# A change to a kernel

A Trainium2 kernel in raw Bass. Each change is traced through the code before it is run; then its result is given, and at the end why.

## The inputs

From the reference program:

~~~python
kernel_name = 'mk_dlrm_tower_d1_rec_r8_f91a1b'
~~~

The reference program's inputs, by name, type and shape:

~~~text
dense_ctx: float32 [2048, 16]
ids: int32 [2048, 39]
tbl_0: float32 [1000, 16]
tbl_1: float32 [1000, 16]
tbl_2: float32 [125000, 16]
tbl_3: float32 [12500, 16]
tbl_4: float32 [12500, 16]
tbl_5: float32 [1000, 16]
tbl_6: float32 [125000, 16]
tbl_7: float32 [12500, 16]
tbl_8: float32 [125000, 16]
tbl_9: float32 [12500, 16]
tbl_10: float32 [1000, 16]
tbl_11: float32 [1250, 16]
tbl_12: float32 [125000, 16]
tbl_13: float32 [125000, 16]
tbl_14: float32 [1000, 16]
tbl_15: float32 [12500, 16]
tbl_16: float32 [125000, 16]
tbl_17: float32 [1000, 16]
tbl_18: float32 [1250, 16]
tbl_19: float32 [1250, 16]
tbl_20: float32 [125000, 16]
tbl_21: float32 [125000, 16]
tbl_22: float32 [12500, 16]
tbl_23: float32 [12500, 16]
tbl_24: float32 [1000, 16]
tbl_25: float32 [1000, 16]
tbl_26: float32 [125000, 16]
tbl_27: float32 [1250, 16]
tbl_28: float32 [125000, 16]
tbl_29: float32 [125000, 16]
tbl_30: float32 [12500, 16]
tbl_31: float32 [12500, 16]
tbl_32: float32 [1000, 16]
tbl_33: float32 [125000, 16]
tbl_34: float32 [1000, 16]
tbl_35: float32 [125000, 16]
tbl_36: float32 [12500, 16]
tbl_37: float32 [1000, 16]
tbl_38: float32 [12500, 16]
W_top1: float32 [272, 512]
b_top1: float32 [512]
W_top2: float32 [512, 256]
b_top2: float32 [256]
W_top3: float32 [256, 1]
L0_rec_W0: float32 [128, 1521]
L0_rec_W1: float32 [128, 4992]
~~~

## The kernel

This version passes the check below. Lines that stand in the diff are not repeated here, as marked.

~~~python
import numpy as np
import concourse.bass as bass
from concourse import mybir
from contextlib import ExitStack
F = 39
D = 16
B = 2048
H = 128
SHIFTS = (F + 1) // 2
PER_TILE = 3
KT = -(-SHIFTS // PER_TILE)
ROWS = PER_TILE * F
TB = 128
TILES = B // TB
CB = 32
COLS = CB * D
CPT = TB // CB
TPI = 2
CPI = CPT * TPI
# ... lines 20 to 38 stand in the diff
    with ctx:
        def sb(name, shape, dt=f32):
            return ctx.enter_context(nc.sbuf_tensor(name, shape, dt))
        def ps(name, shape, dt=f32):
# ... lines 43 to 55 stand in the diff
        wt2 = sb("wt2", [128, M1, H2])
        wt3 = sb("wt3", [128, M2])
        bias1 = sb("bias1", [128, M1])
        bias2 = sb("bias2", [128, M2])
# ... lines 60 to 94 stand in the diff
        e3_in_ps = sem("e3_in_ps")
# ... lines 96 to 113 stand in the diff
        h2_ready = sem("h2_ready")
        y_in_ps = sem("y_in_ps")
        y_ready = sem("y_ready")
        y_stored = sem("y_stored")
# ... lines 118 to 129 stand in the diff
            sp.dma_start(wt1_dense[:, :], w_top1[2 * H:2 * H + D, :]).then_inc(mlp_loaded, 16)
            sp.dma_start(wt2[:, :, :], w_top2.rearrange("(k p) n -> p k n", p=128)).then_inc(mlp_loaded, 16)
            sp.dma_start(wt3[:, :], w_top3).then_inc(mlp_loaded, 16)
            sp.dma_start(bias1[:, :], b_top1).then_inc(mlp_loaded, 16)
            sp.dma_start(bias2[:, :], b_top2).then_inc(mlp_loaded, 16)
            with sp.Fori(1, ITERS) as it:
# ... lines 136 to 144 stand in the diff
                for slot in range(TPI):
                    pool.wait_ge(ids_loaded[slot], it * 16 + 16)
                    after(pool, split_done, (it - 1) * TPI + slot + 1)
                    pool.sem_inc(tiles_begun, 1)
                    for f in range(F):
                        nc.gpsimd.indirect_dma_start(
                            out=e_rows[slot][:, f * D:(f + 1) * D], out_offset=None, in_=tables[f],
                            in_offset=bass.IndirectOffsetOnAxis(ap=ids_sb[slot][:, f:f + 1], axis=0),
                        ).then_inc(gathered[slot], 16)
            body(0)
            with pool.Fori(1, ITERS) as it:
# ... lines 156 to 422 stand in the diff
    nc = _bacc.Bacc("TRN2", target_bir_lowering=False, num_devices=1)
    arrays, aps = {}, {}
    given = {name: np.ascontiguousarray(inputs[name]) for name in _INS}
    given.update(_constants())
    w0 = given["L0_rec_W0"].reshape(H, F, F)
    j = np.tile(np.arange(F), KT * PER_TILE)
    k = (j + np.repeat(np.arange(KT * PER_TILE), F)) % F
    both = np.stack([w0[:, j, k], w0[:, k, j]])
    given["L0_rec_W0"] = np.ascontiguousarray(both.reshape(2, H, KT, ROWS).transpose(3, 0, 2, 1))
    given["L0_rec_W1"] = np.ascontiguousarray(given["L0_rec_W1"].reshape(H, H, F).transpose(1, 2, 0))
    given["dense_ctx"] = np.ascontiguousarray(given["dense_ctx"].T)
    for name in ("b_top1", "b_top2", "W_top3"):
        given[name] = np.ascontiguousarray(given[name].reshape(-1, 128).T)
    for name, a in given.items():
        arrays[f"in_{name}_dram"] = a
        aps[name] = nc.dram_tensor(f"in_{name}_dram", a.shape, mybir.dt.from_np(a.dtype), kind="ExternalInput").ap()
    out = nc.dram_tensor("out_0_dram", (B, 1), mybir.dt.float32, kind="ExternalOutput").ap()
    cin_tower(nc, aps["dense_ctx"], aps["ids"], [aps[f"tbl_{f}"] for f in range(F)], aps["W_top1"], aps["b_top1"],
              aps["W_top2"], aps["b_top2"], aps["W_top3"], aps["L0_rec_W0"], aps["L0_rec_W1"],
              aps["select"], aps["pair_mask"], aps["identity"], out)
    r = _run(nc, [arrays], core_ids=[0])
    return r.results[0]["out_0_dram"]
~~~

## The check

Each version is built for the chip and then run in the instruction-level simulator with its race detector on. The run must end, and the outputs must be finite and agree with the reference within bounds. A version can fail by a data race, a semaphore race, a deadlock, NaN or inf, wrong values, a read of memory that it has not written, or a refusal by the build. The simulator fills memory that was never written with NaN and refuses most reads of bytes that still belong to an earlier tile. The race detector takes semaphore waits and drains, with what follows from them, as order. Queue order serves between TensorE's matmuls and transposes, except in the row-tile case below; on another engine it does not order a compute instruction's write after an earlier compute instruction's read, whatever the distance. It also counts as data races, when nothing orders them, two engines on one PSUM bank and 32-partition quadrant, reads included; two matmuls from different row tiles of one tiling mode into one bank and quadrant; and two Pool instructions in which different Q7 cores both read or both write the same 16 partitions, the cores being counted from each operand's start partition. A wait on an engine's compute instruction covers its earlier compute instructions. Most reads of SBUF or PSUM bytes last written under another tensor's name are refused, padding included.

## Change 1, to the kernel above

~~~diff
--- before.py
+++ after.py
@@ -20,19 +20,30 @@
 NB = TB * TPI
 ITERS = B // NB
 Q = COLS // 128
+RG = 4
 FO = F + 1
+ET = 4
+DPB = D // ET
 H1, H2 = 512, 256
 M1, M2 = H1 // 128, H2 // 128
-PRING = 4
+RING = 4
+GROUPS = 5
+PER_GROUP = -(-F // GROUPS)
 def after(engine, semaphore, value):
     if isinstance(value, int) and value <= 0:
         return
     engine.wait_ge(semaphore, value)
 def rows_of(k):
     return min(PER_TILE, SHIFTS - k * PER_TILE) * F
+def group_fields(n):
+    return range(n * PER_GROUP, min((n + 1) * PER_GROUP, F))
+def chunk_after(it, c):
+    return (it, c + 1) if c + 1 < CPI else (it + 1, 0)
+def chunk_before(it, c):
+    return (it, c - 1) if c else (it - 1, CPI - 1)
 def cin_tower(nc, dense_t, ids, tables, w_top1, b_top1, w_top2, b_top2, w_top3, w0, w1,
               select, pair_mask, identity, out):
-    f32, bf16, i32 = mybir.dt.float32, mybir.dt.bfloat16, mybir.dt.int32
+    f32, f32r, i32 = mybir.dt.float32, mybir.dt.float32r, mybir.dt.int32
     ALU = mybir.AluOpType
     ACT = mybir.ActivationFunctionType
     ctx = ExitStack()
@@ -43,13 +54,12 @@
             return ctx.enter_context(nc.psum_tensor(name, shape, dt))
         def sem(name):
             return ctx.enter_context(nc.semaphore(name))
-        select_f = sb("select_f", [ROWS, ROWS + SHIFTS * F])
-        select_b = sb("select_b", [ROWS, ROWS + SHIFTS * F], bf16)
+        SELECTED = ROWS + SHIFTS * F + 2 * FO
+        select_r = sb("select_r", [2 * F, SELECTED], f32r)
         mask = sb("mask", [128, 2])
         ident = sb("ident", [128, 128])
-        ident_b = sb("ident_b", [128, 128], bf16)
-        w0_both = sb("w0_both", [ROWS, 2, KT, H])
-        w0T = sb("w0T", [ROWS, KT, H])
+        w0_hi = sb("w0_hi", [ROWS, KT, H], f32r)
+        w0_lo = sb("w0_lo", [ROWS, KT, H], f32r)
         w1T = sb("w1T", [H, F, H])
         wt1_cin = sb("wt1_cin", [128, 2, H1])
         wt1_dense = sb("wt1_dense", [D, H1])
@@ -60,35 +70,42 @@
         denseT = sb("denseT", [D, B])
         ids_sb = [sb(f"ids_sb{n}", [128, F], i32) for n in range(2)]
         e_rows = [sb(f"e_rows{n}", [128, F * D]) for n in range(2)]
-        e_rest = sb("e_rest", [128, D, F])
-        e_parts = [sb(f"e_parts{n}", [128, D, 3, F], bf16) for n in range(2)]
-        eT = [sb(f"eT{n}", [ROWS, TB, D], bf16) for n in range(2)]
+        e_parts = sb("e_parts", [128, D, 2, F])
+        eT = [sb(f"eT{n}", [2 * F, TB, D], f32r) for n in range(2)]
         e3 = [sb(f"e3_{n}", [ROWS, COLS]) for n in range(2)]
-        products = sb("products", [ROWS, PRING, COLS])
+        products = sb("products", [ROWS, RING, COLS])
+        product_hi = sb("product_hi", [ROWS, RING, COLS], f32r)
+        product_lo = sb("product_lo", [ROWS, RING, COLS], f32r)
         x1 = sb("x1", [H, COLS])
-        x1T = sb("x1T", [128, Q, H])
-        e_diag = sb("e_diag", [128, Q, 2, FO])
-        G = sb("G", [H, FO, NB])
+        x1T_hi = sb("x1T_hi", [128, Q, H], f32r)
+        x1T_lo = sb("x1T_lo", [128, Q, H], f32r)
+        e_diag = sb("e_diag", [128, 2, Q, 2, FO], f32r)
+        G = sb("G", [H, FO, 2 * NB])
+        staging = G[:, :, :].rearrange("p f b -> p (f b)")
+        w0_both = staging[0:ROWS, 0:2 * KT * H].rearrange("p (a k h) -> p a k h", a=2, k=KT)
+        w0_sum = w0_both[:, 0, :, :]
+        select_f = staging[0:2 * F, 2 * KT * H:2 * KT * H + SELECTED]
         z2 = sb("z2", [H, NB])
-        dense_now = sb("dense_now", [D, NB])
         h1 = sb("h1", [128, M1, NB])
         h2 = sb("h2", [128, M2, NB])
-        y = sb("y", [1, B])
+        y = sb("y", [1, NB])
         rep_ps = [ps(f"rep_ps{n}", [128, COLS]) for n in range(2)]
         x1_ps = ps("x1_ps", [H, COLS])
         aux_ps = ps("aux_ps", [128, 512])
-        g_ps = [ps(f"g_ps{n}", [128, 512]) for n in range(4)]
+        g_ps = [ps(f"g_ps{n}", [128, 512]) for n in range(RG)]
         consts_loaded = sem("consts_loaded")
         w0_loaded = sem("w0_loaded")
         w1_loaded = sem("w1_loaded")
         dense_loaded = sem("dense_loaded")
         mlp_loaded = sem("mlp_loaded")
-        consts_cast = sem("consts_cast")
-        w0_summed = sem("w0_summed")
+        select_ready = sem("select_ready")
+        diag_initialised = sem("diag_initialised")
+        w0_step = sem("w0_step")
+        w0_split = sem("w0_split")
         ids_loaded = [sem(f"ids_loaded{n}") for n in range(2)]
         gathered = [sem(f"gathered{n}") for n in range(2)]
         tiles_begun = sem("tiles_begun")
-        split_step = sem("split_step")
+        e_hi_ready = sem("e_hi_ready")
         split_done = sem("split_done")
         eT_in_ps = sem("eT_in_ps")
         eT_ready = sem("eT_ready")
@@ -96,18 +113,19 @@
         e3_ready = sem("e3_ready")
         rep_in_ps = sem("rep_in_ps")
         product_ready = sem("product_ready")
+        hi_ready = sem("hi_ready")
+        lo_ready = sem("lo_ready")
         x1_in_ps = sem("x1_in_ps")
         x1_ready = sem("x1_ready")
         e_in_ps = sem("e_in_ps")
         e_diag_ready = sem("e_diag_ready")
         x1T_in_ps = sem("x1T_in_ps")
-        x1T_ready = sem("x1T_ready")
+        x1T_hi_ready = sem("x1T_hi_ready")
+        x1T_lo_ready = sem("x1T_lo_ready")
         g_in_ps = sem("g_in_ps")
-        g_ready_act = sem("g_ready_act")
-        g_ready_dve = sem("g_ready_dve")
+        g_ready = sem("g_ready")
         z2_in_ps = sem("z2_in_ps")
         z2_ready = sem("z2_ready")
-        dense_ready = sem("dense_ready")
         h1_in_ps = sem("h1_in_ps")
         h1_ready = sem("h1_ready")
         h2_in_ps = sem("h2_in_ps")
@@ -118,12 +136,12 @@
         block = ctx.enter_context(nc.Block())
         @block.sync
         def _(sp):
-            sp.dma_start(ids_sb[0][:, :], ids[0:TB, :]).then_inc(ids_loaded[0], 16)
-            sp.dma_start(ids_sb[1][:, :], ids[TB:2 * TB, :]).then_inc(ids_loaded[1], 16)
+            for slot in range(TPI):
+                sp.dma_start(ids_sb[slot][:, :], ids[slot * TB:(slot + 1) * TB, :]).then_inc(ids_loaded[slot], 16)
             sp.dma_start(ident[:, :], identity).then_inc(consts_loaded, 16)
-            sp.dma_start(select_f[:, :], select).then_inc(consts_loaded, 16)
+            sp.dma_start(select_f, select).then_inc(consts_loaded, 16)
             sp.dma_start(mask[:, :], pair_mask).then_inc(consts_loaded, 16)
-            sp.dma_start(w0_both[:, :, :, :], w0).then_inc(w0_loaded, 16)
+            sp.dma_start(w0_both, w0).then_inc(w0_loaded, 16)
             sp.dma_start(denseT[:, :], dense_t).then_inc(dense_loaded, 16)
             sp.dma_start(w1T[:, :, :], w1).then_inc(w1_loaded, 16)
             sp.dma_start(wt1_cin[:, :, :], w_top1[0:2 * H, :].rearrange("(k p) n -> p k n", p=128)).then_inc(mlp_loaded, 16)
@@ -136,9 +154,7 @@
                 for slot in range(TPI):
                     sp.wait_ge(gathered[slot], it * (16 * F))
                     sp.dma_start(ids_sb[slot][:, :], ids[bass.ds(it * NB + slot * TB, TB), :]).then_inc(ids_loaded[slot], 16)
-            sp.wait_ge(y_ready, ITERS)
-            sp.dma_start(out.rearrange("b o -> o b"), y[:, :]).then_inc(y_stored, 16)
-            sp.wait_ge(y_stored, 16)
+            sp.wait_ge(y_stored, 16 * ITERS)
         @block.gpsimd
         def _(pool):
             def body(it):
@@ -156,267 +172,378 @@
                 body(it)
         @block.tensor
         def _(pe):
-            pe.wait_ge(consts_cast, 2)
-            pe.wait_ge(w0_summed, 2)
-            pe.wait_ge(w1_loaded, 16)
-            pe.wait_ge(mlp_loaded, 6 * 16)
             def columns(c):
                 return eT[c // CPT][:, :, :].rearrange("r b d -> r (b d)")[:, c % CPT * COLS:(c % CPT + 1) * COLS]
-            def transpose_e(it, slot):
-                pe.wait_ge(split_done, it * TPI + slot + 1)
-                for half in range(2):
-                    if half == 0:
-                        after(pe, x1T_ready, it * CPI + (0 if slot == 0 else 2))
-                    else:
-                        pe.wait_ge(eT_ready, it * 2 * TPI + slot * 2 + 1)
-                    halves = aux_ps[:, :].bitcast(bf16).rearrange("r (d b) -> r d b", b=TB)
-                    for d in range(D // 2):
-                        last = nc.tensor.transpose(halves[0:ROWS, d, :], e_parts[slot][:, half * 8 + d, :, :].rearrange("b q f -> b (q f)"), ident_b[:, :])
+            def transpose_e(t, batches, banks):
+                pe.wait_ge(split_done, t + 1)
+                for n, bank in zip(batches, banks):
+                    if n > bank:
+                        pe.wait_ge(eT_ready, t * ET + 1)
+                    for m in range(DPB):
+                        last = nc.tensor.transpose(g_ps[bank][0:2 * F, m * TB:(m + 1) * TB],
+                                                   e_parts[:, n * DPB + m, :, :].rearrange("b q f -> b (q f)"), ident[:, :])
                     last.then_inc(eT_in_ps, 1)
             def replicate_e3(it, c):
                 g = it * CPI + c
-                after(pe, product_ready, (g - 1) * KT + KT - 1)
-                nc.tensor.matmul(rep_ps[0][0:ROWS, :], select_b[:, 0:ROWS], columns(c), start=True, stop=True).then_inc(e3_in_ps, 1)
+                if c % CPT == 0:
+                    pe.wait_ge(eT_ready, (it * TPI + c // CPT + 1) * ET)
+                after(pe, product_ready, g * KT - 1)
+                nc.tensor.matmul(rep_ps[0][0:ROWS, :], select_r[:, 0:ROWS], columns(c), start=True, stop=True).then_inc(e3_in_ps, 1)
             def replicate(it, c, k):
                 g = it * CPI + c
                 if k == 1:
                     pe.wait_ge(e3_ready, g + 1)
                 else:
-                    after(pe, product_ready, g * KT + k - 1 if k else g * KT)
+                    after(pe, product_ready, g * KT + max(k - 1, 0))
                 rows = rows_of(k)
-                nc.tensor.matmul(rep_ps[(k + 1) % 2][0:rows, :], select_b[:, ROWS + k * ROWS:ROWS + k * ROWS + rows],
+                nc.tensor.matmul(rep_ps[(k + 1) % 2][0:rows, :], select_r[:, ROWS + k * ROWS:ROWS + k * ROWS + rows],
                                  columns(c), start=True, stop=True).then_inc(rep_in_ps, 1)
-            def tail_e(it, c):
-                g = it * CPI + c
-                if c == 0:
-                    pe.wait_ge(eT_ready, it * 2 * TPI + 2)
-                elif c == 2:
-                    pe.wait_ge(eT_ready, it * 2 * TPI + 4)
-                else:
-                    after(pe, x1T_ready, g)
+            def contract(it, c, k):
+                g = it * CPI + c
+                if k == 0:
+                    after(pe, x1_ready, g)
+                pe.wait_ge(hi_ready, g * KT + k + 1)
+                rows, slot = rows_of(k), (c * KT + k) % RING
+                nc.tensor.matmul(x1_ps[:, :], w0_hi[0:rows, k, :], product_hi[0:rows, slot, :], start=(k == 0), stop=False)
+                nc.tensor.matmul(x1_ps[:, :], w0_lo[0:rows, k, :], product_hi[0:rows, slot, :], start=False, stop=False)
+                pe.wait_ge(lo_ready, g * KT + k + 1)
+                last = nc.tensor.matmul(x1_ps[:, :], w0_hi[0:rows, k, :], product_lo[0:rows, slot, :],
+                                        start=False, stop=(k == KT - 1))
+                if k == KT - 1:
+                    last.then_inc(x1_in_ps, 1)
+            def spread_e(it, c):
+                after(pe, x1T_lo_ready, it * CPI + c)
                 for q in range(Q):
-                    last = nc.tensor.matmul(aux_ps[:, q * FO:q * FO + F], columns(c)[:, q * 128:(q + 1) * 128],
-                                            select_b[:, 0:F], start=True, stop=True)
+                    last = nc.tensor.matmul(aux_ps[:, q * 2 * FO:(q + 1) * 2 * FO], columns(c)[:, q * 128:(q + 1) * 128],
+                                            select_r[:, ROWS + SHIFTS * F:SELECTED], start=True, stop=True)
                 last.then_inc(e_in_ps, 1)
-            def tail_x1T(it, c):
-                g = it * CPI + c
-                pe.wait_ge(e_diag_ready, g + 1)
+            def transpose_x1(it, c):
+                g = it * CPI + c
                 pe.wait_ge(x1_ready, g + 1)
+                pe.wait_ge(e_diag_ready, 2 * (g + 1))
                 for q in range(Q):
                     last = nc.tensor.transpose(aux_ps[:, q * 128:(q + 1) * 128], x1[:, q * 128:(q + 1) * 128], ident[:, :])
                 last.then_inc(x1T_in_ps, 1)
-            def tail_g(it, c):
-                g = it * CPI + c
-                pe.wait_ge(x1T_ready, g + 1)
-                after(pe, g_ready_act, 2 * g)
-                after(pe, g_ready_dve, 2 * g)
-                if c == 0:
-                    after(pe, y_ready, it)
+            def make_g(it, c):
+                g = it * CPI + c
+                pe.wait_ge(x1T_hi_ready, g + 1)
+                pe.wait_ge(x1T_lo_ready, g + 1)
+                after(pe, g_ready, RG * g)
                 for q in range(Q):
-                    for r in range(4):
-                        last = nc.tensor.matmul(g_ps[r][:, q * 2 * FO:(q + 1) * 2 * FO], x1T[32 * r:32 * (r + 1), q, :],
-                                                e_diag[32 * r:32 * (r + 1), q, :, :].rearrange("p b f -> p (b f)"),
-                                                start=True, stop=True)
+                    for part, (x, e) in enumerate(((x1T_hi, 0), (x1T_hi, 1), (x1T_lo, 0))):
+                        for r in range(RG):
+                            rr = slice(32 * r, 32 * (r + 1))
+                            last = nc.tensor.matmul(g_ps[r][:, q * 2 * FO:(q + 1) * 2 * FO], x[rr, q, :],
+                                                    e_diag[rr, e, q, :, :].rearrange("p b f -> p (b f)"),
+                                                    start=(part == 0), stop=(part == 2))
                 last.then_inc(g_in_ps, 1)
-            def chunk(it, c):
-                g = it * CPI + c
-                if c == 0:
-                    transpose_e(it, 0)
-                    pe.wait_ge(eT_ready, it * 2 * TPI + 2)
-                    replicate_e3(it, 0)
-                    replicate(it, 0, 0)
-                    replicate(it, 0, 1)
-                for k in range(KT):
-                    if k + 2 < KT:
-                        replicate(it, c, k + 2)
-                    elif k + 2 == KT and c + 1 < CPI:
-                        if c + 1 == CPT:
-                            pe.wait_ge(eT_ready, it * 2 * TPI + 4)
-                        replicate_e3(it, c + 1)
-                    elif c + 1 < CPI:
-                        replicate(it, c + 1, 0)
-                    if k == 0:
-                        after(pe, x1_ready, g)
-                    pe.wait_ge(product_ready, g * KT + k + 1)
-                    rows = rows_of(k)
-                    last = nc.tensor.matmul(x1_ps[:, :], w0T[0:rows, k, :], products[0:rows, (c * KT + k) % PRING, :],
-                                            start=(k == 0), stop=(k == KT - 1))
-                    if k == 0 and c > 0:
-                        tail_e(it, c - 1)
-                    if k == 2 and c > 0:
-                        tail_x1T(it, c - 1)
-                    if k == 5 and c > 0:
-                        tail_g(it, c - 1)
-                        if c == 2:
-                            transpose_e(it, 1)
-                last.then_inc(x1_in_ps, 1)
-                if c + 1 < CPI:
-                    replicate(it, c + 1, 1)
-            def head(it):
-                pe.wait_ge(g_ready_act, 2 * CPI * (it + 1))
-                pe.wait_ge(g_ready_dve, 2 * CPI * (it + 1))
-                for j in range(F):
-                    last = nc.tensor.matmul(g_ps[0][:, 0:NB], w1T[:, j, :], G[:, j, :], start=(j == 0), stop=(j == F - 1))
-                last.then_inc(z2_in_ps, 1)
-                pe.wait_ge(dense_ready, it + 1)
-                pe.wait_ge(z2_ready, it + 1)
-                for m in range(M1):
-                    to = g_ps[1 + m // 2][:, m % 2 * NB:(m % 2 + 1) * NB]
+            def layer1(it, fields, n, bank):
+                for j in fields:
+                    last = nc.tensor.matmul(g_ps[bank][:, 0:NB], w1T[:, j, :], G[:, j, bass.ds(it % 2 * NB, NB)],
+                                            start=(j == group_fields(n)[0]), stop=(j == group_fields(n)[-1]))
+                if fields[-1] == group_fields(n)[-1]:
+                    last.then_inc(z2_in_ps, 1)
+            def mlp1(it, pair):
+                pe.wait_ge(z2_ready, (it + 1) * GROUPS)
+                for n in range(2):
+                    m = 2 * pair + n
+                    to = g_ps[1 + pair][:, n * NB:(n + 1) * NB]
                     mm = slice(m * 128, (m + 1) * 128)
-                    nc.tensor.matmul(to, wt1_cin[:, 0, mm], G[:, F, :], start=True, stop=False)
-                    nc.tensor.matmul(to, wt1_dense[:, mm], dense_now[:, :], start=False, stop=False)
+                    nc.tensor.matmul(to, wt1_cin[:, 0, mm], G[:, F, bass.ds(it % 2 * NB, NB)], start=True, stop=False)
+                    nc.tensor.matmul(to, wt1_dense[:, mm], denseT[:, bass.ds(it * NB, NB)], start=False, stop=False)
                     last = nc.tensor.matmul(to, wt1_cin[:, 1, mm], z2[:, :], start=False, stop=True)
-                    if m % 2:
-                        last.then_inc(h1_in_ps, 1)
+                last.then_inc(h1_in_ps, 1)
+            def mlp2(it, m):
                 pe.wait_ge(h1_ready, (it + 1) * M1)
-                for m in range(M2):
-                    for k in range(M1):
-                        last = nc.tensor.matmul(g_ps[3][:, m * NB:(m + 1) * NB], wt2[:, k, m * 128:(m + 1) * 128], h1[:, k, :],
-                                                start=(k == 0), stop=(k == M1 - 1))
-                last.then_inc(h2_in_ps, 1)
+                for k in range(M1):
+                    last = nc.tensor.matmul(g_ps[0][:, m * NB:(m + 1) * NB], wt2[:, k, m * 128:(m + 1) * 128], h1[:, k, :],
+                                            start=(k == 0), stop=(k == M1 - 1))
+                if m == M2 - 1:
+                    last.then_inc(h2_in_ps, 1)
+            def mlp3(it):
                 pe.wait_ge(h2_ready, (it + 1) * M2)
                 for k in range(M2):
                     last = nc.tensor.matmul(g_ps[0][0:1, 0:NB], wt3[:, k:k + 1], h2[:, k, :], start=(k == 0), stop=(k == M2 - 1))
                 last.then_inc(y_in_ps, 1)
-            def body(it):
+            def chunk(it, c, first=False, final=False):
+                g = it * CPI + c
+                has_last = not (first and c == 0)
+                has_next = not (final and c == CPI - 1)
+                makes_eT = c % CPT == CPT - 1 and has_next
+                for k in range(KT):
+                    for ahead in ((2, 3) if k == 0 else (k + 3,)):
+                        if ahead < KT:
+                            replicate(it, c, ahead)
+                        elif has_next and ahead == KT:
+                            replicate_e3(*chunk_after(it, c))
+                        elif has_next:
+                            replicate(*chunk_after(it, c), ahead - KT - 1)
+                    contract(it, c, k)
+                    if k == 0 and has_last:
+                        spread_e(*chunk_before(it, c))
+                    if k == 1 and makes_eT:
+                        after(pe, g_ready, RG * (g - 1))
+                        transpose_e(it * TPI + c // CPT + 1, (0, 1), (1, 2))
+                    if k == 2 and has_last:
+                        transpose_x1(*chunk_before(it, c))
+                    if k == 2 and makes_eT:
+                        transpose_e(it * TPI + c // CPT + 1, (2, 3), (3, 1))
+                    if not first:
+                        if 1 <= c <= GROUPS and 2 <= k <= 4:
+                            pe.wait_ge(g_ready, RG * (g - 1))
+                            fields = group_fields(c - 1)[3 * (k - 2):3 * (k - 1)]
+                            layer1(it - 1, fields, c - 1, 0)
+                        if c == 6 and 2 <= k <= 3:
+                            pe.wait_ge(g_ready, RG * (g - 1))
+                            mlp1(it - 1, k - 2)
+                        if c == 7 and 2 <= k <= 3:
+                            pe.wait_ge(g_ready, RG * (g - 1))
+                            mlp2(it - 1, k - 2)
+                        if c == 7 and k == 5:
+                            mlp3(it - 1)
+                if has_last:
+                    if not first:
+                        if 1 <= c <= GROUPS:
+                            pe.wait_ge(z2_ready, (it - 1) * GROUPS + c)
+                        if c == 6:
+                            pe.wait_ge(h1_ready, it * M1)
+                        if c == 7:
+                            pe.wait_ge(y_ready, it)
+                    if makes_eT:
+                        pe.wait_ge(eT_ready, (it * TPI + c // CPT + 2) * ET)
+                    make_g(*chunk_before(it, c))
+            pe.wait_ge(consts_loaded, 48)
+            transpose_e(0, (0, 1, 2, 3), (0, 1, 2, 3))
+            pe.wait_ge(select_ready, 1)
+            pe.wait_ge(w0_split, 2)
+            replicate_e3(0, 0)
+            replicate(0, 0, 0)
+            replicate(0, 0, 1)
+            for c in range(CPI):
+                chunk(0, c, first=True)
+            pe.wait_ge(w1_loaded, 16)
+            pe.wait_ge(dense_loaded, 16)
+            pe.wait_ge(mlp_loaded, 6 * 16)
+            with pe.Fori(1, ITERS - 1) as it:
                 for c in range(CPI):
                     chunk(it, c)
-                tail_e(it, CPI - 1)
-                tail_x1T(it, CPI - 1)
-                tail_g(it, CPI - 1)
-                head(it)
-            body(0)
-            with pe.Fori(1, ITERS) as it:
-                body(it)
-        def g_columns(c, r):
-            view = G[:, :, c * CB:(c + 1) * CB].rearrange("i f (q r b) -> i r q b f", r=4, b=2)
-            return view[:, r, :, :, :]
-        def g_bank(r):
-            return g_ps[r][:, 0:Q * 2 * FO].rearrange("i (q b f) -> i q b f", b=2, f=FO)
+            end = ITERS - 1
+            for c in range(CPI):
+                chunk(end, c, final=True)
+            spread_e(end, CPI - 1)
+            transpose_x1(end, CPI - 1)
+            make_g(end, CPI - 1)
+            pe.wait_ge(g_ready, RG * CPI * ITERS)
+            for n in range(GROUPS):
+                if n >= RG:
+                    pe.wait_ge(z2_ready, end * GROUPS + n - RG + 1)
+                layer1(end, group_fields(n), n, n % RG)
+            for pair in range(M1 // 2):
+                mlp1(end, pair)
+            for m in range(M2):
+                mlp2(end, m)
+            mlp3(end)
         @block.scalar
         def _(act):
-            def copy_eT(it, slot):
-                for half in range(2):
-                    act.wait_ge(eT_in_ps, it * 2 * TPI + slot * 2 + half + 1)
-                    nc.scalar.copy(eT[slot][:, :, half * 8:(half + 1) * 8].rearrange("r b d -> r d b"),
-                                   aux_ps[0:ROWS, :].bitcast(bf16).rearrange("r (d b) -> r d b", b=TB)).then_inc(eT_ready, 1)
+            def copy_eT(slot, t, batches, banks):
+                for n, bank in zip(batches, banks):
+                    act.wait_ge(eT_in_ps, t * ET + n + 1)
+                    nc.scalar.copy(eT[slot][:, :, n * DPB:(n + 1) * DPB].rearrange("r b d -> r d b"),
+                                   g_ps[bank][0:2 * F, :].rearrange("r (d b) -> r d b", b=TB)).then_inc(eT_ready, 1)
             def copy_e3(it, c):
                 act.wait_ge(e3_in_ps, it * CPI + c + 1)
                 nc.scalar.copy(e3[c % 2][:, :], rep_ps[0][0:ROWS, :]).then_inc(e3_ready, 1)
-            def copy_x1T(it, c):
+            def round_product(it, c, k):
+                g = it * CPI + c
+                act.wait_ge(product_ready, g * KT + k + 1)
+                n, rows = c * KT + k, rows_of(k)
+                nc.scalar.copy(product_hi[0:rows, n % RING, :], products[0:rows, n % RING, :]).then_inc(hi_ready, 1)
+            def copy_x1(it, c):
+                act.wait_ge(x1_in_ps, it * CPI + c + 1)
+                nc.scalar.copy(x1[:, :], x1_ps[:, :]).then_inc(x1_ready, 1)
+            def round_x1T(it, c):
                 act.wait_ge(x1T_in_ps, it * CPI + c + 1)
-                nc.scalar.copy(x1T[:, :, :].rearrange("p q i -> p (q i)"), aux_ps[:, :]).then_inc(x1T_ready, 1)
-            def copy_g(it, c):
+                nc.scalar.copy(x1T_hi[:, :, :].rearrange("p q i -> p (q i)"), aux_ps[:, :]).then_inc(x1T_hi_ready, 1)
+            def copy_g(it, c, banks):
                 act.wait_ge(g_in_ps, it * CPI + c + 1)
-                for r in (0, 1):
-                    nc.scalar.copy(g_columns(c, r), g_bank(r)).then_inc(g_ready_act, 1)
-            def body(it):
-                copy_eT(it, 0)
-                copy_e3(it, 0)
-                after(act, h1_in_ps, it * 2)
-                nc.scalar.copy(dense_now[:, :], denseT[:, bass.ds(it * NB, NB)]).then_inc(dense_ready, 1)
-                for c in range(CPI):
-                    if c > 0:
-                        copy_x1T(it, c - 1)
-                    if c == 2:
-                        copy_g(it, c - 1)
-                        copy_eT(it, 1)
-                        copy_e3(it, c + 1)
-                    else:
-                        if c > 0:
-                            copy_g(it, c - 1)
-                        if c + 1 < CPI:
-                            copy_e3(it, c + 1)
-                    act.wait_ge(x1_in_ps, it * CPI + c + 1)
-                    nc.scalar.copy(x1[:, :], x1_ps[:, :]).then_inc(x1_ready, 1)
-                copy_x1T(it, CPI - 1)
-                copy_g(it, CPI - 1)
-                act.wait_ge(z2_in_ps, it + 1)
-                nc.scalar.copy(z2[:, :], g_ps[0][:, 0:NB]).then_inc(z2_ready, 1)
-                for m in range(M1):
-                    act.wait_ge(h1_in_ps, it * 2 + m // 2 + 1)
-                    nc.scalar.activation(h1[:, m, :], g_ps[1 + m // 2][:, m % 2 * NB:(m % 2 + 1) * NB], ACT.Relu,
+                view = G[:, :, bass.ds(it % 2 * NB + c * CB, CB)].rearrange("i f (q r b) -> i r q b f", r=RG, b=2)
+                for r in banks:
+                    nc.scalar.copy(view[:, r, :, :, :],
+                                   g_ps[r][:, 0:Q * 2 * FO].rearrange("i (q b f) -> i q b f", b=2, f=FO)).then_inc(g_ready, 1)
+            def relu1(it, pair):
+                act.wait_ge(h1_in_ps, it * 2 + pair + 1)
+                for m in (2 * pair, 2 * pair + 1):
+                    nc.scalar.activation(h1[:, m, :], g_ps[1 + pair][:, m % 2 * NB:(m % 2 + 1) * NB], ACT.Relu,
                                          bias=bias1[:, m:m + 1]).then_inc(h1_ready, 1)
+            def relu2(it):
                 act.wait_ge(h2_in_ps, it + 1)
                 for m in range(M2):
-                    nc.scalar.activation(h2[:, m, :], g_ps[3][:, m * NB:(m + 1) * NB], ACT.Relu,
+                    nc.scalar.activation(h2[:, m, :], g_ps[0][:, m * NB:(m + 1) * NB], ACT.Relu,
                                          bias=bias2[:, m:m + 1]).then_inc(h2_ready, 1)
+            def store_y(it):
                 act.wait_ge(y_in_ps, it + 1)
-                nc.scalar.copy(y[:, bass.ds(it * NB, NB)], g_ps[0][0:1, 0:NB]).then_inc(y_ready, 1)
+                after(act, y_stored, 16 * it)
+                nc.scalar.copy(y[:, :], g_ps[0][0:1, 0:NB]).then_inc(y_ready, 1)
+                act.wait_ge(y_ready, it + 1)
+                act.dma_start(out.rearrange("b o -> o b")[:, bass.ds(it * NB, NB)], y[:, :]).then_inc(y_stored, 16)
+            def chunk(it, c, first=False, final=False):
+                has_last = not (first and c == 0)
+                has_last2 = not (first and c <= 1)
+                has_next = not (final and c == CPI - 1)
+                makes_eT = c % CPT == CPT - 1 and has_next
+                last = chunk_before(it, c)
+                next_slot, next_tile = (c // CPT + 1) % TPI, it * TPI + c // CPT + 1
+                if has_last:
+                    copy_x1(*last)
+                for k in range(KT):
+                    if k == 4 and has_next:
+                        copy_e3(*chunk_after(it, c))
+                    if k + 1 < KT:
+                        round_product(it, c, k + 1)
+                    elif has_next:
+                        round_product(*chunk_after(it, c), 0)
+                    if k == 0 and has_last2:
+                        copy_g(*chunk_before(*last), (0, 1))
+                    if k == 1 and has_last2:
+                        copy_g(*chunk_before(*last), (2, 3))
+                    if k == 1 and makes_eT:
+                        copy_eT(next_slot, next_tile, (0, 1), (1, 2))
+                    if k == 2 and makes_eT:
+                        copy_eT(next_slot, next_tile, (2, 3), (3, 1))
+                    if k == 2 and has_last:
+                        round_x1T(*last)
+                    if not first:
+                        if c == 6 and 3 <= k <= 4:
+                            relu1(it - 1, k - 3)
+                        if c == 7 and k == 4:
+                            relu2(it - 1)
+                        if c == 7 and k == 5:
+                            store_y(it - 1)
+            copy_eT(0, 0, (0, 1, 2, 3), (0, 1, 2, 3))
             act.wait_ge(mlp_loaded, 6 * 16)
-            act.wait_ge(dense_loaded, 16)
-            body(0)
-            with act.Fori(1, ITERS) as it:
-                body(it)
+            copy_e3(0, 0)
+            round_product(0, 0, 0)
+            for c in range(CPI):
+                chunk(0, c, first=True)
+            with act.Fori(1, ITERS - 1) as it:
+                for c in range(CPI):
+                    chunk(it, c)
+            end = ITERS - 1
+            for c in range(CPI):
+                chunk(end, c, final=True)
+            copy_x1(end, CPI - 1)
+            copy_g(end, CPI - 2, (0, 1, 2, 3))
+            round_x1T(end, CPI - 1)
+            copy_g(end, CPI - 1, (0, 1, 2, 3))
+            for pair in range(M1 // 2):
+                relu1(end, pair)
+            relu2(end)
+            store_y(end)
         @block.vector
         def _(dve):
             dve.wait_ge(consts_loaded, 48)
-            nc.vector.tensor_copy(ident_b[:, :], ident[:, :]).then_inc(consts_cast, 1)
-            nc.vector.tensor_copy(select_b[:, :], select_f[:, :]).then_inc(consts_cast, 1)
-            nc.vector.tensor_copy(e_diag[:, :, :, F], mask[:, :].rearrange("p (u b) -> p u b", u=1).to_broadcast([128, Q, 2]))
+            nc.vector.tensor_copy(select_r[:, :], select_f).then_inc(select_ready, 1)
+            ones = mask[:, :].rearrange("p (u b) -> p u b", u=1).to_broadcast([128, Q, 2])
+            nc.vector.tensor_copy(e_diag[:, 0, :, :, F], ones)
+            nc.vector.tensor_scalar(e_diag[:, 1, :, :, F], ones, 0.0, None, ALU.mult).then_inc(diag_initialised, 1)
             dve.wait_ge(w0_loaded, 16)
-            nc.vector.tensor_tensor(w0T[:, :, :], w0_both[:, 0, :, :], w0_both[:, 1, :, :], ALU.add).then_inc(w0_summed, 1)
-            dve.wait_ge(w0_summed, 1)
-            nc.vector.tensor_copy(w0T[0:F, 0, :], w0_both[0:F, 0, 0, :]).then_inc(w0_summed, 1)
-            def split(it, slot):
-                t = it * TPI + slot
+            nc.vector.memset(w0_both[0:F, 1, 0, :], 0.0).then_inc(w0_step, 1)
+            dve.wait_ge(w0_step, 1)
+            nc.vector.tensor_tensor(w0_sum, w0_sum, w0_both[:, 1, :, :], ALU.add).then_inc(w0_step, 1)
+            dve.wait_ge(w0_step, 2)
+            nc.vector.tensor_copy(w0_hi[:, :, :], w0_sum).then_inc(w0_split, 1)
+            dve.wait_ge(w0_split, 1)
+            nc.vector.tensor_tensor(w0_lo[:, :, :], w0_sum, w0_hi[:, :, :].bitcast(f32), ALU.subtract).then_inc(w0_split, 1)
+            def split(t, it, slot):
                 e = e_rows[slot][:, :].rearrange("b (f d) -> b d f", d=D)
-                parts = e_parts[slot]
                 dve.wait_ge(gathered[slot], (it + 1) * (16 * F))
-                after(dve, eT_in_ps, 2 * (t - 1))
-                nc.vector.tensor_copy(parts[:, :, 0, :], e).then_inc(split_step, 1)
-                dve.wait_ge(split_step, t * 3 + 1)
-                nc.vector.tensor_tensor(e_rest[:, :, :], e, parts[:, :, 0, :], ALU.subtract).then_inc(split_step, 1)
-                dve.wait_ge(split_step, t * 3 + 2)
-                nc.vector.tensor_copy(parts[:, :, 1, :], e_rest[:, :, :]).then_inc(split_step, 1)
-                dve.wait_ge(split_step, t * 3 + 3)
-                nc.vector.tensor_tensor(parts[:, :, 2, :], e_rest[:, :, :], parts[:, :, 1, :], ALU.subtract).then_inc(split_done, 1)
+                after(dve, eT_in_ps, ET * t)
+                nc.vector.tensor_copy(e_parts[:, :, 0, :].bitcast(f32r), e).then_inc(e_hi_ready, 1)
+                dve.wait_ge(e_hi_ready, t + 1)
+                nc.vector.tensor_tensor(e_parts[:, :, 1, :], e, e_parts[:, :, 0, :], ALU.subtract).then_inc(split_done, 1)
             def multiply(it, c, k):
                 g = it * CPI + c
-                rows = rows_of(k)
+                n, rows = c * KT + k, rows_of(k)
                 if k == 0:
                     dve.wait_ge(e3_ready, g + 1)
                 dve.wait_ge(rep_in_ps, g * KT + k + 1)
-                nc.vector.tensor_tensor(products[0:rows, (c * KT + k) % PRING, :], rep_ps[(k + 1) % 2][0:rows, :],
+                nc.vector.tensor_tensor(products[0:rows, n % RING, :], rep_ps[(k + 1) % 2][0:rows, :],
                                         e3[c % 2][0:rows, :], ALU.mult).then_inc(product_ready, 1)
+            def lower_part(it, c, k):
+                g = it * CPI + c
+                n, rows = c * KT + k, rows_of(k)
+                dve.wait_ge(hi_ready, g * KT + k + 1)
+                nc.vector.tensor_tensor(product_lo[0:rows, n % RING, :], products[0:rows, n % RING, :],
+                                        product_hi[0:rows, n % RING, :].bitcast(f32), ALU.subtract).then_inc(lo_ready, 1)
             def diagonal(it, c):
                 dve.wait_ge(e_in_ps, it * CPI + c + 1)
-                src = aux_ps[:, 0:Q * FO].rearrange("p (q u f) -> p q u f", u=1, f=FO)[:, :, :, 0:F]
-                nc.vector.tensor_tensor(e_diag[:, :, :, 0:F], src.to_broadcast([128, Q, 2, F]),
-                                        mask[:, :].rearrange("p (u b v) -> p u b v", u=1, v=1).to_broadcast([128, Q, 2, F]),
-                                        ALU.mult).then_inc(e_diag_ready, 1)
-            def copy_g(it, c):
-                dve.wait_ge(g_in_ps, it * CPI + c + 1)
-                for r in (2, 3):
-                    nc.vector.tensor_copy(g_columns(c, r), g_bank(r)).then_inc(g_ready_dve, 1)
-            def body(it):
-                split(it, 0)
+                for part in range(2):
+                    src = aux_ps[:, 0:Q * 2 * FO].rearrange("p (q a u f) -> p q a u f", a=2, u=1, f=FO)[:, :, part, :, 0:F]
+                    nc.vector.tensor_tensor(e_diag[:, part, :, :, 0:F], src.to_broadcast([128, Q, 2, F]),
+                                            mask[:, :].rearrange("p (u b v) -> p u b v", u=1, v=1).to_broadcast([128, Q, 2, F]),
+                                            ALU.mult).then_inc(e_diag_ready, 1)
+            def lower_x1T(it, c):
+                dve.wait_ge(x1T_hi_ready, it * CPI + c + 1)
+                nc.vector.tensor_tensor(x1T_lo[:, :, :].rearrange("p q i -> p (q i)"), aux_ps[:, :],
+                                        x1T_hi[:, :, :].rearrange("p q i -> p (q i)").bitcast(f32),
+                                        ALU.subtract).then_inc(x1T_lo_ready, 1)
+            def add_layer1(it, n, bank):
+                dve.wait_ge(z2_in_ps, it * GROUPS + n + 1)
+                if n == 0:
+                    nc.vector.tensor_copy(z2[:, :], g_ps[bank][:, 0:NB]).then_inc(z2_ready, 1)
+                else:
+                    dve.wait_ge(z2_ready, it * GROUPS + n)
+                    nc.vector.tensor_tensor(z2[:, :], g_ps[bank][:, 0:NB], z2[:, :], ALU.add).then_inc(z2_ready, 1)
+            def chunk(it, c, first=False, final=False):
+                has_last = not (first and c == 0)
+                has_next = not (final and c == CPI - 1)
+                last = chunk_before(it, c)
+                for k in range(KT):
+                    if k + 1 < KT:
+                        multiply(it, c, k + 1)
+                    elif has_next:
+                        multiply(*chunk_after(it, c), 0)
+                    lower_part(it, c, k)
+                    if k == 1 and has_last:
+                        diagonal(*last)
+                    if k == 3 and has_last:
+                        lower_x1T(*last)
+                    if k == 4 and c == 2:
+                        split(it * TPI + 1, it, 1)
+                    if k == 4 and c == 6 and not final:
+                        split(it * TPI + 2, it + 1, 0)
+                    if k == 4 and 1 <= c <= GROUPS and not first:
+                        add_layer1(it - 1, c - 1, 0)
+            dve.wait_ge(diag_initialised, 1)
+            split(0, 0, 0)
+            multiply(0, 0, 0)
+            for c in range(CPI):
+                chunk(0, c, first=True)
+            with dve.Fori(1, ITERS - 1) as it:
                 for c in range(CPI):
-                    for k in range(KT):
-                        if k == 2 and c > 1:
-                            copy_g(it, c - 2)
-                        if k == 3 and c > 0:
-                            diagonal(it, c - 1)
-                        multiply(it, c, k)
-                    if c == 0:
-                        split(it, 1)
-                copy_g(it, CPI - 2)
-                diagonal(it, CPI - 1)
-                copy_g(it, CPI - 1)
-            body(0)
-            with dve.Fori(1, ITERS) as it:
-                body(it)
+                    chunk(it, c)
+            end = ITERS - 1
+            for c in range(CPI):
+                chunk(end, c, final=True)
+            diagonal(end, CPI - 1)
+            lower_x1T(end, CPI - 1)
+            for n in range(GROUPS):
+                add_layer1(end, n, n % RG)
 _INS = ["dense_ctx", "ids"] + [f"tbl_{f}" for f in range(F)] + [
     "W_top1", "b_top1", "W_top2", "b_top2", "W_top3", "L0_rec_W0", "L0_rec_W1"]
 def _constants():
-    select = np.zeros((3, F, ROWS + SHIFTS * F), np.float32)
+    copies = np.zeros((2, F, ROWS + SHIFTS * F), np.float32)
     for j in range(F):
         for s in range(PER_TILE):
-            select[:, j, s * F + j] = 1.0
+            copies[:, j, s * F + j] = 1.0
         for s in range(SHIFTS):
-            select[:, (j + s) % F, ROWS + s * F + j] = 1.0
+            copies[:, (j + s) % F, ROWS + s * F + j] = 1.0
+    parts = np.zeros((2, F, 2, FO), np.float32)
+    for part in range(2):
+        parts[part, np.arange(F), part, np.arange(F)] = 1.0
+    select = np.concatenate([copies.reshape(2 * F, -1), parts.reshape(2 * F, -1)], axis=1)
     pair = (np.arange(128)[:, None] // D % 2 == np.arange(2)[None, :]).astype(np.float32)
-    return {"select": select.reshape(ROWS, -1), "pair_mask": pair, "identity": np.eye(128, dtype=np.float32)}
+    return {"select": select, "pair_mask": pair, "identity": np.eye(128, dtype=np.float32)}
 def kernel(**inputs):
     import concourse.bacc as _bacc
     from concourse.bass_utils import run_bass_kernel_spmd as _run
~~~

### Trace

1. The diff, hunk by hunk.
- Constants: RG=4, ET=4, DPB=4, RING=4, GROUPS=5, PER_GROUP=8, plus chunk helpers. Derived: KT=7, ROWS=117, CPI=8, NB=256, ITERS=8, Q=4, FO=40.
- SBUF: f32 (for `eT`, bf16) becomes f32r hi/lo pairs (`w0_hi/lo`, `product_hi/lo`, `x1T_hi/lo`, `e_diag`, `eT`). `e_parts` is single, `G` holds two halves, and `w0_both` and `select_f` become views of `G`.
- PSUM: eight banks still (2 rep, x1, aux, 4 g).
- Semaphores: new per-step names; `y_stored` counts eight stores.
- SP: loads into the views; y is stored by ACT.
- PE, ACT, DVE: work is pipelined across chunks and iterations, with first and last peeled. `_constants`: `select` becomes [78, 977].

2. Space. Bytes per partition: constants and w0 11596; w1T 19968; MLP weights and biases 10272; denseT 8192; ids 312; e_rows 4992; e_parts 4992; eT 16384; e3 4096; products 24576; x1 2048; x1T 4096; e_diag 2560; G 81920; z2, h1, h2, y 8192. The total is 204196 against about 212992 usable: it fits.

3. The aliased staging. `w0_both` takes 1792 elements and `select_f` 977, of 20480 in `G`. Can `copy_g` overwrite them early? ACT's first `copy_g` waits `g_in_ps`; PE passed `pe.wait_ge(select_ready, 1)` and `pe.wait_ge(w0_split, 2)` before any `make_g`, and those come from DVE's last reads. The tensor name is `G` throughout. In DVE's setup, memset, add, copy and subtract are separated by `w0_step` 1, 2 and `w0_split` 1. Closed.

4. E split and transposes. `after(dve, eT_in_ps, ET * t)` with t=1 needs 4: all four batches of tile 0 read. `e_hi_ready` >= t+1 orders the subtraction. Gathers into `e_rows[slot]` wait `split_done` (it-1)*2+slot+1, incremented by the last reader. In chunk 3, k=1, PE waits g_ready 4*(g-1), in iteration 0 that is 8, and ACT gives copies 0 and 1 by its k=1. Batches 0,1 use banks 1,2; batches 2,3 use 3,1. The reuse of bank 1 by batch 3 waits `eT_ready, t * ET + 1`, its copy. Bank 0, where `layer1` accumulates, is left alone. `eT[1]` is rewritten in chunk 3; its last reader, `spread_e(it-1, 7)`, ran in chunk 0 ahead of the transposes on PE. `eT[0]` is rewritten in chunk 7, after `spread_e(it, 3)` in chunk 4.

5. Replication banks. k uses bank (k+1)%2. k=0 goes to bank 1, last read by k=6 of the previous chunk: wait g*7. e3 goes to bank 0, last read by k=5: wait g*7-1. k=1 waits `e3_ready`. k>=2 waits g*7+k-1, the product of k-2. No bank is shared at one time.

6. The RING of four. Does DVE rewrite `products` slot n%4 while its own `lower_part(n-4)` read is unordered? Queue order would not serve. `multiply(n)` waits `rep_in_ps` n+1. PE issues replicate k+3 before contract k, hence after contract k-1, which waited `lo_ready` for n-4. At the seam, replicates 2 and 3 of the next chunk are issued at k=0, after contract 6; n-4 for k=3 is exactly 6. So `rep_in_ps` carries `lo_ready(n-4)`, and through it `hi_ready(n-4)`. PE's reads of hi and lo for n-4 precede replicate n too, and the Trainium skill's TensorE page has matmuls completing in program order. 56%4=0, so slots continue over the iteration seam. Closed.

7. x1 and aux. x1 copy: contract k=0 waits `x1_ready` g. `spread_e(g)` waits `x1T_lo_ready` g, so aux is free; `transpose_x1` waits `e_diag_ready` 2(g+1), matching two increments. ACT reads aux for hi, then DVE only after `x1T_hi_ready`: the two readers never meet on the bank, which the Trainium skill's PSUM page counts as a collision even for reads. `diagonal(g)` overwrites `e_diag` after `e_in_ps`, which PE raises after `make_g(g-1)`. Column F of `e_diag` is set once (mask, then zeros) and the select columns for F are zero, so all 80 columns per q are written.

8. `make_g`. For each q, three parts accumulate with start at part 0; q's group is closed before q+1 starts, so the bit clear over the bank harms nothing. Each row tile has its own bank. The operands are all f32r. `g_ready` 4*g means copies 0..g-1; ACT does `copy_g(g-1)` at chunk g+1, k=0 and 1, before PE's chunk end. Closed.

9. MLP overlap. Layer 1 of it-1 runs in chunks 1..5, fields 3,3,2 (last group 3,3,1). At c=1 g_ready 4*8*it covers all the previous chunks. `add_layer1` waits z2_in_ps and, for n>0, z2_ready; `make_g` waits (it-1)*5+c. At c=6 `mlp1` uses banks 1,2, with `h1_ready` it*4 before `make_g`. At c=7 `mlp2` and `mlp3` use bank 0, separated by `h2_ready`; `y_ready` it precedes `make_g`. `G` half (it+1)%2 is next written after `g_in_ps` of chunk (it+1,0), behind `mlp1(it-1)` on PE.

10. Deadlock walk, a middle chunk. PE k=4 `replicate_e3` needs product 5: DVE's k=4 multiply, needing rep 5 from PE k=2. ACT sits in `copy_e3` before rounding 5; DVE's `lower_part` 4 needs hi 4, done at ACT's k=3. DVE's `add_layer1` at k=4 needs `layer1` ended at PE k=4, after contract 4, whose lo 4 precedes it on DVE. At c=7, ACT k=4 gives h2 and PE k=5 `mlp3` feeds ACT k=5 `store_y`; contract 5 needs hi 5, rounded at ACT k=4. DVE k=3 `lower_x1T` needs ACT k=2, which needs PE k=2. No cycle.

11. Peeled end. Final chunk 7 replicates nothing ahead; ACT does `copy_x1`, `copy_g` 6, `round_x1T`, `copy_g` 7, matching PE. `layer1` n=4 reuses bank 0 after z2_ready end*5+1. `y` is overwritten after `y_stored` 16*it and stored after `y_ready`; SP waits 128 = 16*8.

12. Legality and values. No DVE instruction takes two PSUM inputs, and SBUF operand pairs start at partition 0. PSUM tensors are fp32. f32r operands are written as f32r by ACT or DVE. Whether the builder limits f32r with 32-row tiles or 117 columns, the Trainium skill does not say. Only lo times lo is dropped, and selection sums hi and lo, so the error stays small. Loop expressions such as `it % 2 * NB` rest on the builder.

13. Weighing. No fault was met. The riskiest new access is DVE's overwrite of a `products` slot after its own read; `pe.wait_ge(lo_ready, g * KT + k + 1)`, ahead of the replicate that feeds the write, closes it. The remaining doubt is f32r acceptance at build. The forecast is a pass.

Verdict before the run: it passes the check (chance of passing: 80 in 100).

### Result

The version passed the check.

## Why change 1 passed

A near version failed with a data race:

~~~text
RaceCondition: Single-core race (core 0)
WRITE(products) without proper synchronization with prior op READ(products) which is DVE instruction #12, but this WRITE is only synchronized with DVE instructions through #10.
Prior Instruction I-5360 : DVE TensorTensor wait:S[hi_ready]>=1 out=[dt.float32r@product_lo_set:[[2048, 117], [1, 512]]] in=[dt.float32@products_set:[[1024, 117], [1, 512]], dt.float32@product_hi_set:[[2048, 117], [1, 512]]] op=AluOpType.subtract  update:S[lo_ready]++1
[cut]
~~~

From that version to this one (the hunks that bear on the fault; 4 others are left out):

~~~diff
--- before.py
+++ after.py
@@ -77,5 +74,5 @@
         eT = [sb(f"eT{n}", [2 * F, TB, D], f32r) for n in range(2)]
         e3 = [sb(f"e3_{n}", [ROWS, COLS]) for n in range(2)]
-        products = sb("products", [ROWS, 2, COLS])
+        products = sb("products", [ROWS, RING, COLS])
         product_hi = sb("product_hi", [ROWS, RING, COLS], f32r)
         product_lo = sb("product_lo", [ROWS, RING, COLS], f32r)
@@ -357,5 +358,5 @@
                 act.wait_ge(product_ready, g * KT + k + 1)
                 n, rows = c * KT + k, rows_of(k)
-                nc.scalar.copy(product_hi[0:rows, n % RING, :], products[0:rows, n % 2, :]).then_inc(hi_ready, 1)
+                nc.scalar.copy(product_hi[0:rows, n % RING, :], products[0:rows, n % RING, :]).then_inc(hi_ready, 1)
             def copy_x1(it, c):
                 act.wait_ge(x1_in_ps, it * CPI + c + 1)
@@ -467,5 +468,5 @@
                     dve.wait_ge(e3_ready, g + 1)
                 dve.wait_ge(rep_in_ps, g * KT + k + 1)
-                nc.vector.tensor_tensor(products[0:rows, n % 2, :], rep_ps[(k + 1) % 2][0:rows, :],
+                nc.vector.tensor_tensor(products[0:rows, n % RING, :], rep_ps[(k + 1) % 2][0:rows, :],
                                         e3[c % 2][0:rows, :], ALU.mult).then_inc(product_ready, 1)
             def lower_part(it, c, k):
@@ -473,5 +474,5 @@
                 n, rows = c * KT + k, rows_of(k)
                 dve.wait_ge(hi_ready, g * KT + k + 1)
-                nc.vector.tensor_tensor(product_lo[0:rows, n % RING, :], products[0:rows, n % 2, :],
+                nc.vector.tensor_tensor(product_lo[0:rows, n % RING, :], products[0:rows, n % RING, :],
                                         product_hi[0:rows, n % RING, :].bitcast(f32), ALU.subtract).then_inc(lo_ready, 1)
             def diagonal(it, c):
~~~

The delicate spot is DVE overwriting a `products` slot that its own `lower_part` has read. The deciding rule comes from the check's statement: on DVE, queue order does not order a write after an earlier read.

With `RING = 4`, product n reuses the slot of n-4. `multiply` n waits for `rep_in_ps`. PE issues replicate k+3 after contract k-1, which passed `pe.wait_ge(lo_ready, g * KT + k + 1)`; taking n = k+3, that covers the read of n-4. For n=4, replicate 4 follows contract 0, which waited `lo_ready` 1.

The near version had two slots, `n % 2`, so n reused the slot of n-2. Its reported read waits `S[hi_ready]>=1`: `lower_part` of product 0, DVE #12. The write is likely `multiply` of product 2, since the message does not name it. Replicate 2 waits only for `product_ready` 1, that is `multiply` 0, likely DVE #10, which fits "through #10". The `lo_ready` wait reaches back four products, not two. Moving write, ACT read and DVE read to `n % RING` makes the slot distance match it. What the two-slot form would do on a chip is not run.

The trace in hindsight. The forecast was right. Step 6 decided it: it asked whether `multiply` rewrites a slot with its own read unordered, and showed that `rep_in_ps` carries `lo_ready(n-4)`, including at the seam, where n-4 is product 6. The near version's race is that question with two slots. The recount agrees: 204196 bytes, `g_ready` 8 in chunk 3 of iteration 0, groups of 3,3,2 and 3,3,1, `y_stored` 128. Step 12 left open whether the builder takes f32r in these shapes and the loop expressions; the pass settles both for the build and the simulator only.

To carry over. When a buffer's slots are reused by the same DVE queue that reads them, compare the slot distance with how many products back the wait chain, through PE here, actually reaches.
